# A change to a kernel

A Trainium2 kernel in raw Bass. Each change is traced through the code before it is run; then its result is given, and at the end why.

## The inputs

From the reference program:

~~~python
kernel_name = 'mk_seq_preln_d1_jaxref_r4_8f208d'
~~~

The reference program's inputs, by name, type and shape:

~~~text
L0_attn_x: float32 [2, 2048, 256]
L0_attn_W: float32 [256, 1024]
L0_attn_b: float32 [1024]
L0_attn_input_bias: float32 [256]
L0_attn_scale: float32 [256]
L0_ffn_ln_gamma: float32 [256]
L0_ffn_ln_beta: float32 [256]
L0_ffn_fc1_q: int32 [256, 1024]
L0_ffn_fc1_scales: float32 [2, 1024]
L0_ffn_fc1_bias: float32 [1024]
L0_ffn_fc2_q: int32 [1024, 256]
L0_ffn_fc2_scales: float32 [8, 256]
L0_ffn_fc2_bias: float32 [256]
~~~

## The kernel

This version passes the check below. Parts that the changes do not touch are left out, as marked.

~~~python
from contextlib import ExitStack
import concourse.bass as bass
from concourse import mybir
F32 = mybir.dt.float32
F32R = mybir.dt.float32r
I32 = mybir.dt.int32
ALU = mybir.AluOpType
ACT = mybir.ActivationFunctionType
P = 128
SEQS, STEPS, D = 2, 2048, 256
GATES, F = 4 * D, 1024
T = 512
TT = T // P
CHUNKS = SEQS * STEPS // T
KD = D // P
KF = F // P
GJ = GATES // P
CAP = 10.0
EPS_N, EPS_RMS, EPS_LN = 1e-6, 1e-8, 1e-5
ZERO_POINT = 128.0
GATE_ORDER = [0, 1, 2, 3, 6, 7, 4, 5]
I_TILES, F_TILES, Z_TILES, O_TILES = (0, 1), (2, 3), (4, 5), (6, 7)
COL_B, COL_IB, COL_GAMMA, COL_BETA, COL_B1 = 0, GJ, GJ + KD, GJ + 2 * KD, GJ + 3 * KD
COLS = COL_B1 + KF
XBUFS = 5
YBUFS = 4
TINY = 2.0 ** -60
IDLE_PASSES = 16
def at(c, per, k):
    return per * c + k
def exists(c):
    return 0 <= c < CHUNKS
def layer(nc, x, w_gates, cols, scale_row, fc1_q, fc1_scale_cols, fc2_q, fc2_scales, b2_row, out):
    x_view = x.rearrange("s (c t p) d -> s c p t d", t=TT, p=P)
    out_view = out.rearrange("s (c t p) d -> s c p t d", t=TT, p=P)
    with ExitStack() as ctx:
        def sb(name, shape, dt=F32):
            return ctx.enter_context(nc.sbuf_tensor(name, shape, dt))
        def ps(name, shape):
            return ctx.enter_context(nc.psum_tensor(name, shape, F32))
        def sem(name):
            return ctx.enter_context(nc.semaphore(name))
# ... lines 43 to 51 left out
        s1 = sb("s1", [P, KD, KF])
        tiny = sb("tiny", [P, KF])
        unit = sb("unit", [P, KF])
        per_unit = sb("per_unit", [P, KF])
        ratio = sb("ratio", [P, KF])
        share = sb("share", [P, KF])
# ... lines 58 to 75 left out
        y_hi = sb("y_hi", [P, KF, T], F32R)
        y_lo = sb("y_lo", [P, KF, T], F32R)
# ... lines 78 to 101 left out
        def z_bank(u):
            return z_ps[:, u].rearrange("p n d -> p (n d)")
        def gate_bank(c, j):
            if c == 1 and j in Z_TILES:
                return z_bank(j - Z_TILES[0])
            if c == 3 and j < 4:
                return mm_ps[:, 2 + j % 2]
            return mm_ps[:, (j + 2) % 4 if c == 2 or (c == 1 and j in O_TILES) else j % 4]
        def fc1_bank(c, j):
            if c == 0 and j in (4, 5):
                return z_bank(j - 4)
            return mm_ps[:, j % 4 if c > 0 else j % 6]
        def fc2_out(c, n):
            if c == CHUNKS - 1 and n == TT - 1:
                return mm_ps[:, 0, 0:D]
            return z_ps[:, n // 2, n % 2]
        def xt(c):
            return [y_hi[:, 0:KD], y_lo[:, 0:KD]] if c == 1 else [xt_hi[:], xt_lo[:]]
        ident_ready, half_ready, zeros_ready = sem("ident_ready"), sem("half_ready"), sem("zeros_ready")
        wg_in = [sem(f"wg_in{k}") for k in range(KD)]
        q1_in, q2_in, s1_in, s2_in, col_in, row_in, b2_in = (sem(n) for n in (
            "q1_in", "q2_in", "s1_in", "s2_in", "col_in", "row_in", "b2_in"))
        bias_ready, b2_halved, carry_zeroed = sem("bias_ready"), sem("b2_halved"), sem("carry_zeroed")
        wg_split_hi, wg_split_lo = sem("wg_split_hi"), sem("wg_split_lo")
        w1_scaled, w1_rounded, w1_ready = sem("w1_scaled"), sem("w1_rounded"), sem("w1_ready")
        unit_step, ratio_step, share_ready = sem("unit_step"), sem("ratio_step"), sem("share_ready")
        ratio_spread, share_spread, share_out = sem("ratio_spread"), sem("share_spread"), sem("share_out")
        w2_scaled, w2_rounded, w2_ready = (sem(n) for n in ("w2_scaled", "w2_rounded", "w2_ready"))
        w1_negated, w2_negated = sem("w1_negated"), sem("w2_negated")
        beta_w1, b1_ready = sem("beta_w1"), sem("b1_ready")
        x_half_landed = sem("x_half_landed")
        x_landed = [sem(f"x_landed{b}") for b in range(XBUFS)]
        out_landed = [sem(f"out_landed{u}") for u in range(2)]
        ln1_stat, ln1_r, xn_done = sem("ln1_stat"), sem("ln1_r"), sem("xn_done")
        xt_ready, xt_hi_done, xt_lo_done = sem("xt_ready"), sem("xt_hi_done"), sem("xt_lo_done")
        pre_done, gate_done = sem("pre_done"), sem("gate_done")
        i_ready, iz_ready = sem("i_ready"), sem("iz_ready")
        max_done, den_done, num_done, carried = (sem(n) for n in ("max_done", "den_done", "num_done", "carried"))
        denom_ready, recip_done = sem("denom_ready"), sem("recip_done")
        oc_ready = sem("oc_ready")
        newton_done, h_done, ht_ready = sem("newton_done"), sem("h_done"), sem("ht_ready")
        sq_done, ms_ready, rrms_ready = sem("sq_done"), sem("ms_ready"), sem("rrms_ready")
        hs_done, x1_done = sem("hs_done"), sem("x1_done")
        ln2_stat, ln2_r, g_done = sem("ln2_stat"), sem("ln2_r"), sem("g_done")
        base_r, base_done, biased = sem("base_r"), sem("base_done"), sem("biased")
        gt_ready, gt_hi_done, gt_lo_done = sem("gt_ready"), sem("gt_hi_done"), sem("gt_lo_done")
        fc1_done, silu_done = sem("fc1_done"), sem("silu_done")
        y_hi_done, y_lo_done = sem("y_hi_done"), sem("y_lo_done")
        fc2_done, final_done = sem("fc2_done"), sem("final_done")
        block = ctx.enter_context(nc.Block())
        @block.sync
        def _(sp):
            def load_x(c):
                if c >= XBUFS:
                    for u in range(2):
                        sp.wait_ge(out_landed[u], at(c - XBUFS, 16, 16))
                sp.dma_start(rows[:, c % XBUFS], x_view[c % SEQS, c // SEQS]).then_inc(x_landed[c % XBUFS], 16)
            sp.dma_start(rows[:, 0, 0:2], x_view[0, 0, :, 0:2]).then_inc(x_half_landed, 16)
            sp.dma_start(wg_raw[:, 0], w_gates[0:P, :]).then_inc(wg_in[0], 16)
            sp.dma_start(col[:], cols).then_inc(col_in, 16)
            load_x(1)
            load_x(2)
            sp.dma_start(q1[:], fc1_q.rearrange("(k p) f -> p k f", p=P)).then_inc(q1_in, 16)
            sp.dma_start(scale_bc[:], scale_row.partition_broadcast(P)).then_inc(row_in, 16)
            sp.dma_start(q2[:], fc2_q.rearrange("(k p) f -> p k f", p=P)).then_inc(q2_in, 16)
            sp.wait_ge(wg_split_lo, KD)
            sp.dma_start(s2, fc2_scales.partition_broadcast(P)).then_inc(s2_in, 16)
            sp.dma_start(b2_bc[:], b2_row.partition_broadcast(P)).then_inc(b2_in, 16)
            load_x(3)
            load_x(4)
            for c in range(CHUNKS):
                for u in range(2 if c < CHUNKS - 1 else 1):
                    sp.wait_ge(final_done, at(c, 2, u + 1))
                    sp.dma_start(out_view[c % SEQS, c // SEQS, :, 2 * u:2 * u + 2],
                                 rows[:, c % XBUFS, 2 * u:2 * u + 2]).then_inc(out_landed[u], 16)
                if exists(c + XBUFS):
                    load_x(c + XBUFS)
            c = CHUNKS - 1
            for n in range(2, TT):
                sp.wait_ge(final_done, at(c, 2, n))
                sp.dma_start(out_view[c % SEQS, c // SEQS, :, n], rows[:, c % XBUFS, n]).then_inc(out_landed[1], 16)
            sp.wait_ge(out_landed[0], 16 * CHUNKS)
            sp.wait_ge(out_landed[1], 16 * (CHUNKS + 1))
        @block.tensor
        def _(pe):
            def three_passes(dst, w_pair, w_at, a_pair, a_at, start, stop):
                (wh, wl), (ah, al) = w_pair, a_pair
                pe.matmul(dst, wh[w_at], ah[a_at], start=start, stop=False)
                pe.matmul(dst, wh[w_at], al[a_at], start=False, stop=False)
                return pe.matmul(dst, wl[w_at], ah[a_at], start=False, stop=stop)
            def gates(c, tiles):
                x_hi, x_lo = xt(c)
                for j in tiles:
# ... lines 195 to 202 left out
                    elif c == 3 and j < 4:
                        pe.wait_ge(silu_done, at(0, 8, j + 1))
                    elif c == 3 and j < 6:
                        pe.wait_ge(silu_done, at(0, 8, j + 3))
                    elif j >= 4:
                        pe.wait_ge(gate_done, at(c, 8, j - 3))
                    elif c >= 3:
                        pe.wait_ge(silu_done, at(c - 3, 8, j + 5))
                    elif c == 2 and j < 2:
                        pe.wait_ge(gate_done, at(1, 8, j + 3))
# ... lines 213 to 247 left out
            def fc1(c, tiles):
                for j in tiles:
                    if c == 0 and j in (4, 5):
                        pe.wait_ge(b1_ready, 2)
                    elif c == 0 and j >= 6:
                        pe.wait_ge(silu_done, at(0, 8, j - 5))
                    elif c == 0 and j < 2:
                        pe.wait_ge(gate_done, at(2, 8, j + 7))
                    elif c == 0:
                        pe.wait_ge(gate_done, at(3, 8, j - 1))
                    elif j >= 4:
                        pe.wait_ge(silu_done, at(c, 8, j - 3))
                    elif exists(c + 2):
                        pe.wait_ge(gate_done, at(c + 2, 8, j + 5))
                    else:
                        pe.wait_ge(silu_done, at(c - 1, 8, j + 5))
                    dst = fc1_bank(c, j)
                    f = slice(j * P, j * P + P)
# ... lines 266 to 277 left out
            def fc2(c, tiles):
                for n in tiles:
                    u = n // 2
                    if n % 2 == 0:
                        if c >= 1:
                            pe.wait_ge(final_done, at(c - 1, 2, u + 1))
                        elif n == 0:
                            pe.wait_ge(silu_done, at(0, 8, 6))
                            pe.wait_ge(w2_ready, 16)
                    for k in range(KF):
                        if n == 0:
                            pe.wait_ge(y_lo_done, at(c, 8, k + 1))
                        ins = three_passes(fc2_out(c, n), (y_hi, y_lo), (slice(None), k, slice(n * P, n * P + P)),
                                           (w2_hi, w2_lo), (slice(None), k), k == 0, k == KF - 1)
                    if n % 2 or (c == CHUNKS - 1 and n == 2):
                        ins.then_inc(fc2_done, 1)
            def fc2_both(c, half):
                for k in range(KF):
                    for u in range(2):
                        if half == 0 and k == 0:
                            pe.wait_ge(final_done, at(c - 1, 2, u + 1))
                        if half == 0 and u == 0:
                            pe.wait_ge(y_lo_done, at(c, 8, k + 1))
                        n = 2 * u + half
                        ins = three_passes(z_ps[:, u, half], (y_hi, y_lo), (slice(None), k, slice(n * P, n * P + P)),
                                           (w2_hi, w2_lo), (slice(None), k), k == 0, k == KF - 1)
                        if half and k == KF - 1:
                            ins.then_inc(fc2_done, 1)
            def x_turned(c):
                pe.wait_ge(xn_done, at(c, 4, 4))
                for k in range(KD):
                    if c in (1, 2):
                        pe.wait_ge(xt_lo_done, at(c - 1, 2, k + 1))
                    elif c == 3:
                        pe.wait_ge(hs_done, at(0, 4, 2 * k + 2))
                    elif c > 3:
                        pe.wait_ge(gt_lo_done, at(c - 3, 2, k + 1))
                    for n in range(TT):
                        ins = pe.transpose(t_ps[:, k, n * P:(n + 1) * P], xn[:, n, k * P:(k + 1) * P], ident[:])
                    ins.then_inc(xt_ready, 1)
            def g_turned(c):
                pe.wait_ge(g_done, at(c, 4, 4))
                for k in range(KD):
                    if c == 0:
                        pe.wait_ge(xt_lo_done, at(3, 2, k + 1))
                    else:
                        pe.wait_ge(hs_done, at(c, 4, 2 * k + 2))
                    for n in range(TT):
                        ins = pe.transpose(t_ps[:, k, n * P:(n + 1) * P], g[:, n, k * P:(k + 1) * P], ident[:])
                    ins.then_inc(gt_ready, 1)
# ... lines 328 to 340 left out
            def shifted_bias():
                pe.wait_ge(w1_scaled, KD)
                pe.wait_ge(gate_done, at(1, 8, 6))
                for j in range(KF):
                    for k in range(KD):
                        f = slice(j * P, (j + 1) * P)
                        ins = pe.matmul(z_ps[:, 0, 0, j:j + 1], w1_f[:, f] if k else w1_hi[:, 0, f].bitcast(F32),
                                        col[:, COL_BETA + k:COL_BETA + k + 1], start=(k == 0), stop=(k == KD - 1))
                ins.then_inc(beta_w1, 1)
            def idle_passes(count):
                for _ in range(count):
                    pe.matmul(mm_ps[:, 3], gt_hi[:, 0, 0:P], gt_hi[:, 0], start=True, stop=True)
            def spread(of, bank):
                for j in range(KF):
                    ins = pe.transpose(bank(j // 4)[:, j % 4 * P:j % 4 * P + P], of[:, j:j + 1].to_broadcast([P, P]),
                                       ident[:])
                return ins
            pe.wait_ge(zeros_ready, 1)
            idle_passes(IDLE_PASSES)
            pe.wait_ge(ident_ready, 2)
            pe.wait_ge(ratio_step, 2)
            spread(ratio, z_bank).then_inc(ratio_spread, 1)
            for n in range(TT):
                pe.wait_ge(xn_done, n + 1)
                for k in range(KD):
                    ins = pe.transpose(t_ps[:, k, n * P:(n + 1) * P], xn[:, n, k * P:(k + 1) * P], ident[:])
                    if n == TT - 1:
                        ins.then_inc(xt_ready, 1)
            pe.wait_ge(share_ready, 1)
            spread(share, lambda u: mm_ps[:, 2 + u]).then_inc(share_spread, 1)
            first_two_gates()
            gates(0, range(2, 5))
# ... lines 373 to 422 left out
        def _(act):
            def capped(c):
                return xn[:].rearrange("p t d -> p (t d)").rearrange("p (k m) -> p k m", m=T) if c == 3 else rec[c % 2][:, 1]
# ... lines 426 to 441 left out
            def exp_i(c):
                act.wait_ge(gate_done, at(c, 8, 2))
                act.activation(rec[c % 2][:, 1], capped(c), ACT.Exp, scale=CAP).then_inc(i_ready, 1)
            def reciprocal(c):
                r = rec[c % 2][:, 1]
                act.wait_ge(denom_ready, at(c, 1, 1))
                act.activation(r, rec[c % 2][:, 0], ACT.Ln).then_inc(recip_done, 1)
                act.wait_ge(recip_done, at(c, 2, 1))
                act.activation(r, r, ACT.Exp, scale=-1.0).then_inc(recip_done, 1)
            def x_normalised(c, tiles=range(TT)):
                act.wait_ge(ln1_r, at(c, 2, 2))
                act.wait_ge(xt_ready, at(c - 1, 2, 2))
                if c == 4:
                    act.wait_ge(i_ready, at(3, 1, 1))
                for n in tiles:
                    act.activation(xn[:, n], rows[:, c % XBUFS, n], ACT.Identity, bias=nr1[:, c % 2, n:n + 1],
                                   scale=r1[:, c % 2, n:n + 1]).then_inc(xn_done, 1)
            def x_high(c):
                if c == 2:
                    act.wait_ge(pre_done, at(0, 8, 8))
                elif c >= 3:
                    act.wait_ge(pre_done, at(c - 1, 8, 8))
                for k in range(KD):
                    act.wait_ge(xt_ready, at(c, 2, k + 1))
                    act.activation(xt(c)[0][:, k], t_ps[:, k], ACT.Copy).then_inc(xt_hi_done, 1)
            def g_high(c):
                for k in range(KD):
                    act.wait_ge(gt_ready, at(c, 2, k + 1))
                    act.activation(gt_hi[:, k], t_ps[:, k], ACT.Copy,
                                   scale=col[:, COL_GAMMA + k:COL_GAMMA + k + 1]).then_inc(gt_hi_done, 1)
            def square_sums(c):
                for n in range(TT):
                    if n % 2 == 0:
                        act.wait_ge(ht_ready, at(c, 2, n // 2 + 1))
                    act.activation(g[:, n], t_ps[:, n // 2, n % 2 * D:n % 2 * D + D], ACT.Square,
                                   accum_out=sumsq[:, c % 2, n:n + 1]).then_inc(sq_done, 1)
            def g_normalised(c):
                act.wait_ge(ln2_r, at(c, 2, 2))
                for n in range(TT):
                    act.activation(g[:, n], rows[:, c % XBUFS, n], ACT.Identity, bias=nr2[:, 1, n:n + 1],
                                   scale=r2[:, 1, n:n + 1]).then_inc(g_done, 1)
            def silu_alone(c, tiles):
                for j in tiles:
                    act.wait_ge(fc1_done, at(c, 8, j + 1))
                    if c >= 1 or j >= YBUFS:
                        act.wait_ge(y_lo_done, at(c, 8, j + 1 - YBUFS))
                    act.activation(y[:, j % YBUFS], fc1_bank(c, j), ACT.Silu, bias=b1_all[:, j:j + 1],
                                   scale=unit[:, j:j + 1]).then_inc(silu_done, 1)
            def silu(c, tiles):
                for j in tiles:
                    act.wait_ge(fc1_done, at(c, 8, j + 1))
                    if c >= 1 or j >= YBUFS:
                        act.wait_ge(y_lo_done, at(c, 8, j + 1 - YBUFS))
                    act.activation(y[:, j % YBUFS], fc1_bank(c, j), ACT.Silu, bias=b1_all[:, j:j + 1],
                                   scale=unit[:, j:j + 1]).then_inc(silu_done, 1)
                    act.wait_ge(silu_done, at(c, 8, j + 1))
                    act.activation(y_hi[:, j], y[:, j % YBUFS], ACT.Copy).then_inc(y_hi_done, 1)
            act.dma_start(rows[:, 0, 2:TT], x_view[0, 0, :, 2:TT]).then_inc(x_landed[0], 16)
            act.dma_start(wg_raw[:, 1], w_gates[P:2 * P, :]).then_inc(wg_in[1], 16)
            act.dma_start(s1[:], fc1_scale_cols).then_inc(s1_in, 16)
            act.preload_act_table_set("sigmoid_and_others")
            for k in range(KD):
                act.wait_ge(wg_in[k], 16)
                act.activation(wg_hi[:, k], wg_raw[:, k], ACT.Copy).then_inc(wg_split_hi, 1)
            x_high(0)
            act.wait_ge(share_spread, 1)
            for u in range(2):
                act.activation(share_bc[:, u * T:(u + 1) * T], mm_ps[:, 2 + u], ACT.Copy).then_inc(share_out, 1)
            act.wait_ge(bias_ready, 3)
            gates(0, I_TILES)
            act.preload_act_table_set("natural_log_exp_and_others")
            exp_i(0)
            act.preload_act_table_set("sigmoid_and_others")
            gates(0, F_TILES)
            x_high(1)
            gates(0, range(4, 7))
            act.wait_ge(w1_scaled, 1)
            act.activation(w1_hi[:, 1], w1_f, ACT.Copy).then_inc(w1_rounded, 1)
# ... lines 520 to 547 left out
            act.wait_ge(b1_ready, 2)
            silu(0, range(0, 4))
            silu_alone(0, range(4, KF))
            square_sums(1)
            act.preload_act_table_set("sigmoid_and_others")
# ... lines 553 to 559 left out
            act.preload_act_table_set("silu_and_others")
            silu(1, range(0, 2))
            x_high(4)
            silu(1, range(2, 5))
            square_sums(2)
            silu(1, range(5, KF))
            act.preload_act_table_set("sigmoid_and_others")
            for t in range(4, CHUNKS - 1):
                if t == 4:
                    gates(t, range(GJ))
# ... lines 570 to 573 left out
                    exp_i(t)
                else:
                    gates(t, range(0, 7))
                    x_normalised(t + 1)
# ... lines 578 to 583 left out
                x_high(t + 1)
                silu(t - 2, range(0, 2))
                square_sums(t - 1)
                silu(t - 2, range(2, KF))
                act.preload_act_table_set("sigmoid_and_others")
            gates(7, range(0, 6))
            act.preload_act_table_set("natural_log_exp_and_others")
            reciprocal(6)
            exp_i(7)
            act.preload_act_table_set("sigmoid_and_others")
            gates(7, range(6, GJ))
            g_high(5)
            act.preload_act_table_set("silu_and_others")
            square_sums(6)
            silu(5, range(KF))
            g_normalised(6)
            act.preload_act_table_set("natural_log_exp_and_others")
            reciprocal(7)
            g_high(6)
            act.preload_act_table_set("silu_and_others")
            silu(6, range(0, 2))
            square_sums(7)
            silu(6, range(2, KF))
            g_high(7)
            silu(7, range(KF))
        @block.vector
        def _(dve):
            def ln1_sums(c):
                b = c % XBUFS
                if c == 0:
                    dve.wait_ge(x_half_landed, 16)
                else:
                    dve.wait_ge(x_landed[b], at(c // XBUFS, 16, 16))
                for n in range(TT):
                    if c == 0 and n == 2:
                        dve.wait_ge(x_landed[0], 16)
                    dve.bn_stats(bn1[:, n], rows[:, b, n]).then_inc(ln1_stat, 1)
            def ln1_means(c):
                s = c % 2
                dve.wait_ge(ln1_stat, at(c, 10, TT))
                for n in range(TT):
                    dve.bn_aggr(mv1[:, n], bn1[:, n]).then_inc(ln1_stat, 1)
                dve.wait_ge(ln1_stat, at(c, 10, 2 * TT))
                if c >= 2:
                    dve.wait_ge(ln1_r, at(c - 2, 2, 2))
                dve.tensor_scalar(ve1[:, s], mv1[:, :, 1], EPS_LN, None, ALU.add).then_inc(ln1_stat, 1)
                dve.tensor_scalar(nm1[:, s], mv1[:, :, 0], -1.0, None, ALU.mult).then_inc(ln1_stat, 1)
            def ln1(c):
                ln1_sums(c)
                ln1_means(c)
            def x_normalised(c):
                dve.wait_ge(ln1_r, at(c, 2, 2))
                if c >= 1:
                    dve.wait_ge(xt_ready, at(c - 1, 2, 2))
                for n in range(TT):
                    dve.tensor_scalar(xn[:, n], rows[:, c % XBUFS, n], r1[:, c % 2, n:n + 1], nr1[:, c % 2, n:n + 1],
                                      ALU.mult, ALU.add).then_inc(xn_done, 1)
            def x_low(c):
                for k in range(KD):
                    dve.wait_ge(xt_hi_done, at(c, 2, k + 1))
                    dve.tensor_tensor(xt(c)[1][:, k], t_ps[:, k], xt(c)[0][:, k].bitcast(F32), ALU.subtract
                                      ).then_inc(xt_lo_done, 1)
            def g_low(c):
                for k in range(KD):
                    dve.wait_ge(gt_hi_done, at(c, 2, k + 1))
                    dve.scalar_tensor_tensor(out=gt_lo[:, k], in0=t_ps[:, k],
                                             scalar=col[:, COL_GAMMA + k:COL_GAMMA + k + 1],
                                             in1=gt_hi[:, k].bitcast(F32), op0=ALU.mult, op1=ALU.subtract
                                             ).then_inc(gt_lo_done, 1)
            def maximum(c, blocks):
                s = c % 2
                dve.wait_ge(i_ready, at(c, 1, 1))
                dve.wait_ge(gate_done, at(c, 8, 4))
                if c >= 2:
                    dve.wait_ge(ht_ready, at(c - 2, 2, 2))
                    dve.wait_ge(carried, at(c - 2, 2, 2))
                else:
                    dve.wait_ge(carry_zeroed, 2)
                for k in blocks:
                    dve.tensor_tensor_scan(rec[s][:, 0, k], f_gate[:, s, k], rec[s][:, 1, k], carry[:, s, 0, k:k + 1],
                                           ALU.mult, ALU.max).then_inc(max_done, 1)
            def denominators(c, blocks):
                s = c % 2
                dve.wait_ge(iz_ready, at(c, 1, 1))
                for k in blocks:
                    dve.tensor_tensor_scan(rec[s][:, 1, k], f_gate[:, s, k], rec[s][:, 1, k], carry[:, s, 1, k:k + 1],
                                           ALU.mult, ALU.add).then_inc(den_done, 1)
            def divisor(c):
                s = c % 2
                dve.wait_ge(max_done, at(c, 2, 2))
                dve.wait_ge(den_done, at(c, 2, 2))
                dve.tensor_copy(carry[:, s, 0:2], rec[s][:, 0:2, :, T - 1]).then_inc(carried, 1)
                dve.wait_ge(carried, at(c, 2, 1))
                dve.scalar_tensor_tensor(out=rec[s][:, 0], in0=rec[s][:, 0], scalar=EPS_N, in1=rec[s][:, 1],
                                         op0=ALU.mult, op1=ALU.add).then_inc(denom_ready, 1)
            def numerators(c, blocks=range(KD)):
                s = c % 2
                for k in blocks:
                    dve.tensor_tensor_scan(rec[s][:, 2, k], f_gate[:, s, k], rec[s][:, 2, k], carry[:, s, 2, k:k + 1],
                                           ALU.mult, ALU.add).then_inc(num_done, 1)
                if blocks[-1] < KD - 1:
                    return
                dve.wait_ge(num_done, at(c, 2, 2))
                dve.tensor_copy(carry[:, s, 2], rec[s][:, 2, :, T - 1]).then_inc(carried, 1)
            def input_times_z(c):
                r = rec[c % 2]
                dve.wait_ge(i_ready, at(c, 1, 1))
                dve.wait_ge(gate_done, at(c, 8, 6))
                dve.tensor_tensor(r[:, 2], r[:, 2], r[:, 1], ALU.mult).then_inc(iz_ready, 1)
            def o_times_c(c):
                oc = rec[c % 2][:, 2]
                dve.wait_ge(carried, at(c, 2, 2))
                dve.wait_ge(gate_done, at(c, 8, 8))
                dve.tensor_tensor(oc, oc, o_gate[:, c % 2], ALU.mult).then_inc(oc_ready, 1)
            def newton(c):
                d = rec[c % 2][:, 0]
                dve.wait_ge(recip_done, at(c, 2, 2))
                dve.tensor_tensor(d, d, rec[c % 2][:, 1], ALU.mult).then_inc(newton_done, 1)
            def refined(c):
                v = rec[c % 2][:, 1]
                dve.wait_ge(newton_done, at(c, 2, 1))
                dve.scalar_tensor_tensor(out=v, in0=rec[c % 2][:, 0], scalar=2.0, in1=v, op0=ALU.subtract,
                                         op1=ALU.mult, reverse0=True).then_inc(newton_done, 1)
            def h(c):
                dve.wait_ge(newton_done, at(c, 2, 2))
                dve.wait_ge(oc_ready, at(c, 1, 1))
                dve.tensor_tensor(rec[c % 2][:, 0], rec[c % 2][:, 1], rec[c % 2][:, 2], ALU.mult).then_inc(h_done, 1)
            def mean_square(c):
                dve.wait_ge(sq_done, at(c, 4, 4))
                dve.tensor_scalar(meansq[:, c % 2], sumsq[:, c % 2], 1.0 / D, EPS_RMS, ALU.mult, ALU.add
                                  ).then_inc(ms_ready, 1)
            def h_scaled(c):
                dve.wait_ge(rrms_ready, at(c, 1, 1))
                for n in range(TT):
                    dve.scalar_tensor_tensor(out=g[:, n], in0=t_ps[:, n // 2, n % 2 * D:n % 2 * D + D],
                                             scalar=rrms[:, c % 2, n:n + 1], in1=scale_bc[:],
                                             op0=ALU.mult, op1=ALU.mult).then_inc(hs_done, 1)
            def residual(c):
                b = c % XBUFS
                dve.wait_ge(hs_done, at(c, 4, 4))
                dve.wait_ge(xn_done, at(c, 4, 4))
                dve.tensor_tensor(rows[:, b], rows[:, b], g[:], ALU.add).then_inc(x1_done, 1)
            def ln2_sums(c):
                dve.wait_ge(x1_done, at(c, 1, 1))
                for n in range(TT):
                    dve.bn_stats(bn2[:, n], rows[:, c % XBUFS, n]).then_inc(ln2_stat, 1)
            def ln2(c):
                s = c % 2
                dve.wait_ge(ln2_stat, at(c, 11, TT))
                for n in range(TT):
                    dve.bn_aggr(mv2[:, n], bn2[:, n]).then_inc(ln2_stat, 1)
                dve.wait_ge(ln2_stat, at(c, 11, 2 * TT))
                if c >= 2:
                    dve.wait_ge(base_r, at(c - 2, 3, 3))
                dve.tensor_scalar(ve2[:, s, 1], mv2[:, :, 1], 1.0 + EPS_LN, EPS_LN * EPS_LN, ALU.mult, ALU.add
                                  ).then_inc(ln2_stat, 1)
                dve.tensor_scalar(nm2[:, s], mv2[:, :, 0], -1.0, None, ALU.mult).then_inc(ln2_stat, 1)
                dve.tensor_scalar(ve2[:, s, 0], mv2[:, :, 1], EPS_LN, None, ALU.add).then_inc(ln2_stat, 1)
            def y_low(c, tiles):
                for j in tiles:
                    dve.wait_ge(y_hi_done, at(c, 8, j + 1))
                    dve.tensor_tensor(y_lo[:, j], y[:, j % YBUFS], y_hi[:, j].bitcast(F32), ALU.subtract
                                      ).then_inc(y_lo_done, 1)
            def y_high(c, j):
                dve.wait_ge(silu_done, at(c, 8, j + 1))
                dve.tensor_copy(y_hi[:, j], y[:, j % YBUFS]).then_inc(y_hi_done, 1)
            def base_bias(c):
                b = c % XBUFS
                dve.wait_ge(b2_halved, 1)
                dve.wait_ge(base_done, at(c, 4, 4))
                dve.tensor_tensor(rows[:, b], rows[:, b], b2_bc[:].unsqueeze(1).to_broadcast([P, TT, D]), ALU.add
                                  ).then_inc(biased, 1)
            def last_final(n):
                b = (CHUNKS - 1) % XBUFS
                dve.wait_ge(fc2_done, at(CHUNKS - 1, 2, n))
                dve.wait_ge(biased, CHUNKS)
                dve.scalar_tensor_tensor(out=rows[:, b, n], in0=fc2_out(CHUNKS - 1, n), scalar=0.5, in1=rows[:, b, n],
                                         op0=ALU.mult, op1=ALU.add).then_inc(final_done, 1)
            def final(c, u):
                b = c % XBUFS
                dve.wait_ge(fc2_done, at(c, 2, u + 1))
                dve.wait_ge(biased, c + 1)
                dve.scalar_tensor_tensor(out=rows[:, b, 2 * u:2 * u + 2], in0=z_ps[:, u], scalar=0.5,
                                         in1=rows[:, b, 2 * u:2 * u + 2], op0=ALU.mult, op1=ALU.add
                                         ).then_inc(final_done, 1)
            dve.memset(gt_hi[:, 0].bitcast(F32), 0.0).then_inc(zeros_ready, 1)
            dve.memset(minus_half[:], -0.5).then_inc(half_ready, 1)
            dve.memset(carry[:, :, 0], 1.0).then_inc(carry_zeroed, 1)
            dve.memset(carry[:, :, 1:3], 0.0).then_inc(carry_zeroed, 1)
            ln1(0)
            dve.wait_ge(unit_step, 3)
            dve.reciprocal(per_unit[:], unit[:]).then_inc(ratio_step, 1)
            dve.wait_ge(ratio_step, 1)
            dve.tensor_tensor(ratio[:], s1[:, 1], per_unit[:], ALU.mult).then_inc(ratio_step, 1)
            x_normalised(0)
            for k in range(KD):
                dve.wait_ge(wg_split_hi, k + 1)
                dve.tensor_tensor(wg_lo[:, k], wg_raw[:, k], wg_hi[:, k].bitcast(F32), ALU.subtract
                                  ).then_inc(wg_split_lo, 1)
            x_low(0)
            dve.wait_ge(col_in, 16)
            dve.scalar_tensor_tensor(out=gate_bias[:, 0:2], in0=col[:, 0:2], scalar=1.0,
                                     in1=col[:, COL_IB:COL_IB + KD], op0=ALU.mult, op1=ALU.add).then_inc(bias_ready, 1)
            dve.tensor_scalar(gate_bias[:, 2:4], col[:, 2:4], -1.0, None, ALU.mult)
            dve.tensor_copy(gate_bias[:, 4:6], col[:, 6:8])
            dve.tensor_copy(gate_bias[:, 6:8], col[:, 4:6]).then_inc(bias_ready, 1)
            dve.wait_ge(bias_ready, 2)
            dve.tensor_scalar(gate_bias[:, 0:2], gate_bias[:, 0:2], 1.0 / CAP, None, ALU.mult).then_inc(bias_ready, 1)
            ln1(1)
            ln1(2)
            x_normalised(1)
            dve.wait_ge(q1_in, 16)
            dve.wait_ge(ratio_spread, 1)
            dve.scalar_tensor_tensor(out=w1_f, in0=q1[:, 1], scalar=-ZERO_POINT,
                                     in1=z_ps[:].rearrange("p u n d -> p (u n d)"),
                                     op0=ALU.add, op1=ALU.mult).then_inc(w1_scaled, 1)
            dve.wait_ge(share_out, 2)
            dve.scalar_tensor_tensor(out=w1_hi[:, 0], in0=q1[:, 0], scalar=-ZERO_POINT, in1=share_bc[:],
                                     op0=ALU.add, op1=ALU.mult).then_inc(w1_scaled, 1)
            maximum(0, range(KD))
            x_low(1)
            denominators(0, range(KD))
            divisor(0)
            numerators(0)
            newton(0)
            refined(0)
            x_low(2)
            o_times_c(0)
# ... lines 812 to 816 left out
            h_scaled(0)
            residual(0)
            ln2_sums(0)
            ln2(0)
            ln1_means(4)
# ... lines 822 to 824 left out
            dve.scalar_tensor_tensor(out=w2_f, in0=q2[:], scalar=-ZERO_POINT, in1=s2,
                                     op0=ALU.add, op1=ALU.mult).then_inc(w2_scaled, 1)
            maximum(1, range(KD))
            dve.wait_ge(beta_w1, 1)
            dve.tensor_tensor(b1_all[:], z_ps[:, 0, 0, 0:KF], unit[:], ALU.mult).then_inc(b1_ready, 1)
            dve.wait_ge(b1_ready, 1)
            dve.tensor_tensor(b1_all[:], b1_all[:], col[:, COL_B1:COL_B1 + KF], ALU.add).then_inc(b1_ready, 1)
            denominators(1, range(0, 1))
            g_low(0)
# ... lines 834 to 855 left out
            numerators(2, range(0, 1))
            g_low(1)
            numerators(2, range(1, KD))
            newton(2)
            o_times_c(2)
            refined(2)
            y_low(1, range(0, 1))
            h(2)
            y_low(1, range(1, 2))
            x_low(4)
            base_bias(0)
            y_low(1, range(2, 3))
            mean_square(2)
            y_low(1, range(3, 4))
            final(0, 0)
            h_scaled(2)
            y_low(1, range(4, 5))
            residual(2)
            y_low(1, range(5, 6))
            final(0, 1)
            ln2_sums(2)
            y_low(1, range(6, 7))
            ln2(2)
            y_low(1, range(7, KF))
            maximum(3, range(KD))
            for t in range(4, CHUNKS - 1):
                if t == 4:
# ... lines 883 to 886 left out
                    o_times_c(t - 1)
                    g_low(t - 2)
                    newton(t - 1)
                    refined(t - 1)
                    h(t - 1)
                    x_low(t + 1)
                    base_bias(t - 3)
                    final(t - 3, 0)
                    y_low(t - 2, range(0, 1))
                    input_times_z(t)
                    y_low(t - 2, range(1, 2))
                else:
                    y_low(t - 3, range(6, KF))
                    ln1(t + 1)
                    if t == 5:
                        maximum(t - 1, range(KD))
                    denominators(t - 1, range(KD))
                    divisor(t - 1)
                    numerators(t - 1)
                    o_times_c(t - 1)
                    base_bias(t - 3)
                    newton(t - 1)
                    refined(t - 1)
                    g_low(t - 2)
                    h(t - 1)
                    final(t - 3, 0)
                    input_times_z(t)
                    x_low(t + 1)
                    maximum(t, range(KD))
                    y_low(t - 2, range(0, 2))
                mean_square(t - 1)
                final(t - 3, 1)
                y_low(t - 2, range(2, 3))
                h_scaled(t - 1)
                y_low(t - 2, range(3, 4))
                residual(t - 1)
                y_low(t - 2, range(4, 5))
                ln2_sums(t - 1)
                y_low(t - 2, range(5, 6))
                ln2(t - 1)
            y_low(4, range(6, KF))
            denominators(6, range(KD))
            divisor(6)
            numerators(6)
            o_times_c(6)
            newton(6)
            refined(6)
            h(6)
            input_times_z(7)
            base_bias(4)
            g_low(5)
            maximum(7, range(KD))
            denominators(7, range(KD))
            final(4, 0)
            mean_square(6)
            divisor(7)
            y_low(5, range(0, 1))
            h_scaled(6)
            y_low(5, range(1, 2))
            final(4, 1)
            residual(6)
            y_low(5, range(2, 4))
            ln2_sums(6)
            y_low(5, range(4, 5))
            ln2(6)
            y_low(5, range(5, KF))
            numerators(7)
            base_bias(5)
            o_times_c(7)
            newton(7)
            g_low(6)
            refined(7)
            h(7)
            final(5, 0)
            final(5, 1)
            y_low(6, range(0, 1))
            base_bias(6)
            y_low(6, range(1, 2))
            mean_square(7)
            y_low(6, range(2, 3))
            h_scaled(7)
            y_low(6, range(3, 4))
            residual(7)
            y_low(6, range(4, 5))
            ln2_sums(7)
            ln2(7)
            y_low(6, range(5, KF))
            g_low(7)
            final(6, 0)
            final(6, 1)
            base_bias(7)
            y_low(7, range(KF))
            final(7, 0)
            last_final(2)
            last_final(3)
        @block.gpsimd
        def _(pool):
            def negated(lo, hi, done):
                pool.tensor_scalar(lo, hi.bitcast(F32), -1.0, 0.0, ALU.mult, ALU.add).then_inc(done, 1)
            def whole_added(lo, whole, done, ready):
                pool.wait_ge(done, 1)
                pool.dma_start(lo, whole, accum_op=ALU.add).then_inc(ready, 16)
            def ln1_root(c):
                s = c % 2
                pool.wait_ge(ln1_stat, at(c, 10, 10))
                if c >= 2:
                    pool.wait_ge(xn_done, at(c - 2, 4, 4))
                pool.tensor_tensor(r1[:, s], ve1[:, s], minus_half[:], ALU.pow).then_inc(ln1_r, 1)
                pool.wait_ge(ln1_r, at(c, 2, 1))
                pool.tensor_tensor(nr1[:, s], nm1[:, s], r1[:, s], ALU.mult).then_inc(ln1_r, 1)
            def input_times_z(c):
                r = rec[c % 2]
                pool.wait_ge(i_ready, at(c, 1, 1))
                pool.wait_ge(gate_done, at(c, 8, 6))
                pool.tensor_tensor(r[:, 2], r[:, 2], r[:, 1], ALU.mult).then_inc(iz_ready, 1)
            def rms_root(c):
                pool.wait_ge(ms_ready, at(c, 1, 1))
                pool.tensor_tensor(rrms[:, c % 2], meansq[:, c % 2], minus_half[:], ALU.pow).then_inc(rrms_ready, 1)
            def ln2_root(c):
                s = c % 2
                pool.wait_ge(ln2_stat, at(c, 11, 11))
                if c >= 1:
                    pool.wait_ge(g_done, at(c - 1, 4, 4))
                pool.tensor_tensor(r2[:, 1], ve2[:, s, 1], minus_half[:], ALU.pow).then_inc(ln2_r, 1)
                pool.wait_ge(ln2_r, at(c, 2, 1))
                pool.tensor_tensor(nr2[:, 1], nm2[:, s], r2[:, 1], ALU.mult).then_inc(ln2_r, 1)
            def g_normalised(c):
                pool.wait_ge(ln2_r, at(c, 2, 2))
                for n in range(TT):
                    pool.tensor_scalar(g[:, n], rows[:, c % XBUFS, n], r2[:, 1, n:n + 1], nr2[:, 1, n:n + 1],
                                       ALU.mult, ALU.add).then_inc(g_done, 1)
            def base(c):
                s, b = c % 2, c % XBUFS
                pool.wait_ge(ln2_stat, at(c, 11, 11))
                if c >= 1:
                    pool.wait_ge(base_done, at(c - 1, 4, 4))
                pool.tensor_tensor(r2[:, 0], ve2[:, s, 0], minus_half[:], ALU.pow).then_inc(base_r, 1)
                pool.wait_ge(base_r, at(c, 3, 1))
                pool.tensor_tensor(nr2[:, 0], nm2[:, s], r2[:, 0], ALU.mult).then_inc(base_r, 1)
                pool.tensor_scalar(up2[:], r2[:, 0], 1.0, None, ALU.add).then_inc(base_r, 1)
                pool.wait_ge(base_r, at(c, 3, 3))
                pool.wait_ge(g_done, at(c, 4, 4))
                for n in range(TT):
                    pool.tensor_scalar(rows[:, b, n], rows[:, b, n], up2[:, n:n + 1], nr2[:, 0, n:n + 1],
                                       ALU.mult, ALU.add).then_inc(base_done, 1)
            pool.memset(ident[:], 0.0).then_inc(ident_ready, 1)
            pool.wait_ge(ident_ready, 1)
            pool.affine_select(out=ident[:], in_=ident[:], compare_op=ALU.not_equal, fill=1.0, base=0,
                               pattern=[[-1, P]], channel_multiplier=1).then_inc(ident_ready, 1)
            pool.wait_ge(s1_in, 16)
            pool.tensor_tensor(tiny[:], s1[:, 0], s1[:, 0], ALU.mult).then_inc(unit_step, 1)
            pool.wait_ge(unit_step, 1)
            pool.tensor_scalar(tiny[:], tiny[:], TINY * TINY, 2.0 * TINY, ALU.is_lt, ALU.mult).then_inc(unit_step, 1)
            pool.wait_ge(unit_step, 2)
            pool.tensor_tensor(unit[:], s1[:, 0], tiny[:], ALU.add).then_inc(unit_step, 1)
            pool.wait_ge(half_ready, 1)
            ln1_root(0)
            pool.wait_ge(ratio_step, 1)
            pool.tensor_tensor(share[:], tiny[:], per_unit[:], ALU.mult).then_inc(unit_step, 1)
            pool.wait_ge(unit_step, 4)
            pool.tensor_scalar(share[:], share[:], -1.0, 1.0, ALU.mult, ALU.add).then_inc(share_ready, 1)
            ln1_root(1)
            ln1_root(2)
            input_times_z(0)
            pool.wait_ge(b2_in, 16)
            pool.tensor_scalar(b2_bc[:], b2_bc[:], 0.5, 0.0, ALU.mult, ALU.add).then_inc(b2_halved, 1)
            pool.wait_ge(w1_rounded, 1)
            pool.wait_ge(h_done, at(0, 1, 1))
            negated(w1_lo[:], w1_hi[:, 1], w1_negated)
            ln1_root(3)
            rms_root(0)
            whole_added(w1_lo[:], w1_f, w1_negated, w1_ready)
            pool.wait_ge(x1_done, at(0, 1, 1))
            input_times_z(1)
            ln2_root(0)
            ln1_root(4)
            pool.wait_ge(w2_rounded, 2)
            negated(w2_lo[:], w2_hi[:], w2_negated)
            whole_added(w2_lo[:], w2_f, w2_negated, w2_ready)
            rms_root(1)
            ln2_root(1)
            base(0)
            pool.wait_ge(h_done, at(2, 1, 1))
            input_times_z(3)
            rms_root(2)
            ln2_root(2)
            g_normalised(2)
            for t in range(4, CHUNKS - 1):
                ln1_root(t + 1)
                base(t - 3)
                rms_root(t - 1)
                ln2_root(t - 1)
                g_normalised(t - 1)
            base(4)
            base(5)
            rms_root(6)
            ln2_root(6)
            base(6)
            rms_root(7)
            ln2_root(7)
            g_normalised(7)
            base(7)
def kernel(L0_attn_x, L0_attn_W, L0_attn_b, L0_attn_input_bias, L0_attn_scale, L0_ffn_ln_gamma, L0_ffn_ln_beta,
           L0_ffn_fc1_q, L0_ffn_fc1_scales, L0_ffn_fc1_bias, L0_ffn_fc2_q, L0_ffn_fc2_scales, L0_ffn_fc2_bias):
    import numpy as np
    import concourse.bacc as bacc
    from concourse.bass_utils import run_bass_kernel_spmd
    def by_partition(v):
        return np.asarray(v).reshape(-1, P).T
    arrays = {
        "x": np.asarray(L0_attn_x),
        "w_gates": np.asarray(L0_attn_W),
        "cols": np.ascontiguousarray(np.concatenate([by_partition(v) for v in (
            L0_attn_b, L0_attn_input_bias, L0_ffn_ln_gamma, L0_ffn_ln_beta, L0_ffn_fc1_bias)], axis=1)),
        "scale_row": np.asarray(L0_attn_scale),
        "fc1_q": np.asarray(L0_ffn_fc1_q),
        "fc1_scale_cols": np.ascontiguousarray(np.stack([by_partition(v) for v in np.asarray(L0_ffn_fc1_scales)],
                                                        axis=1)),
        "fc2_q": np.asarray(L0_ffn_fc2_q),
# ... lines 1106 to 1109 left out
    args = [nc.dram_tensor(n, a.shape, mybir.dt.from_np(a.dtype), kind="ExternalInput").ap() for n, a in arrays.items()]
    out = nc.dram_tensor("out", (SEQS, STEPS, D), F32, kind="ExternalOutput").ap()
# ... lines 1112 to 1115 left out
~~~

## The check

Each version is built for the chip and then run in the instruction-level simulator with its race detector on. The run must end, and the outputs must be finite and agree with the reference within bounds. A version can fail by a data race, a semaphore race, a deadlock, NaN or inf, wrong values, a read of memory that it has not written, or a refusal by the build. The simulator fills memory that was never written with NaN and refuses most reads of bytes that still belong to an earlier tile. The race detector takes semaphore waits and drains, with what follows from them, as order. Queue order serves between TensorE's matmuls and transposes, except in the row-tile case below; on another engine it does not order a compute instruction's write after an earlier compute instruction's read, whatever the distance. It also counts as data races, when nothing orders them, two engines on one PSUM bank and 32-partition quadrant, reads included; two matmuls from different row tiles of one tiling mode into one bank and quadrant; and two Pool instructions in which different Q7 cores both read or both write the same 16 partitions, the cores being counted from each operand's start partition. A wait on an engine's compute instruction covers its earlier compute instructions. Most reads of SBUF or PSUM bytes last written under another tensor's name are refused, padding included.

## Change 1, to the kernel above

~~~diff
--- before.py
+++ after.py
@@ -146,7 +146,7 @@
         base_r, base_done, biased = sem("base_r"), sem("base_done"), sem("biased")
         gt_ready, gt_hi_done, gt_lo_done = sem("gt_ready"), sem("gt_hi_done"), sem("gt_lo_done")
         fc1_done, silu_done = sem("fc1_done"), sem("silu_done")
-        y_hi_done, y_lo_done = sem("y_hi_done"), sem("y_lo_done")
+        y_hi_done, y_lo_done, y_hi_own = sem("y_hi_done"), sem("y_lo_done"), sem("y_hi_own")
         fc2_done, final_done = sem("fc2_done"), sem("final_done")
         block = ctx.enter_context(nc.Block())
         @block.sync
@@ -498,7 +498,6 @@
                     act.activation(y_hi[:, j], y[:, j % YBUFS], ACT.Copy).then_inc(y_hi_done, 1)
             act.dma_start(rows[:, 0, 2:TT], x_view[0, 0, :, 2:TT]).then_inc(x_landed[0], 16)
             act.dma_start(wg_raw[:, 1], w_gates[P:2 * P, :]).then_inc(wg_in[1], 16)
-            act.dma_start(s1[:], fc1_scale_cols).then_inc(s1_in, 16)
             act.preload_act_table_set("sigmoid_and_others")
             for k in range(KD):
                 act.wait_ge(wg_in[k], 16)
@@ -603,9 +602,12 @@
             act.preload_act_table_set("silu_and_others")
             silu(6, range(0, 2))
             square_sums(7)
-            silu(6, range(2, KF))
+            silu(6, range(2, 6))
+            silu_alone(6, range(6, KF))
             g_high(7)
-            silu(7, range(KF))
+            for j in range(0, KF, 2):
+                silu(7, range(j, j + 1))
+                silu_alone(7, range(j + 1, j + 2))
         @block.vector
         def _(dve):
             def ln1_sums(c):
@@ -747,6 +749,16 @@
             def y_high(c, j):
                 dve.wait_ge(silu_done, at(c, 8, j + 1))
                 dve.tensor_copy(y_hi[:, j], y[:, j % YBUFS]).then_inc(y_hi_done, 1)
+            def y_split_last(j):
+                c = CHUNKS - 1
+                if j % 2:
+                    dve.wait_ge(silu_done, at(c, 8, j + 1))
+                    dve.tensor_copy(y_hi[:, j], y[:, j % YBUFS]).then_inc(y_hi_own, 1)
+                    dve.wait_ge(y_hi_own, (j + 1) // 2)
+                else:
+                    dve.wait_ge(y_hi_done, at(c, 8, j // 2 + 1))
+                dve.tensor_tensor(y_lo[:, j], y[:, j % YBUFS], y_hi[:, j].bitcast(F32), ALU.subtract
+                                  ).then_inc(y_lo_done, 1)
             def base_bias(c):
                 b = c % XBUFS
                 dve.wait_ge(b2_halved, 1)
@@ -771,10 +783,19 @@
             dve.memset(carry[:, :, 0], 1.0).then_inc(carry_zeroed, 1)
             dve.memset(carry[:, :, 1:3], 0.0).then_inc(carry_zeroed, 1)
             ln1(0)
+            dve.wait_ge(s1_in, 16)
+            dve.tensor_tensor(tiny[:], s1[:, 0], s1[:, 0], ALU.mult).then_inc(unit_step, 1)
+            dve.wait_ge(unit_step, 1)
+            dve.tensor_scalar(tiny[:], tiny[:], TINY * TINY, 2.0 * TINY, ALU.is_lt, ALU.mult).then_inc(unit_step, 1)
+            dve.wait_ge(unit_step, 2)
+            dve.tensor_tensor(unit[:], s1[:, 0], tiny[:], ALU.add).then_inc(unit_step, 1)
             dve.wait_ge(unit_step, 3)
             dve.reciprocal(per_unit[:], unit[:]).then_inc(ratio_step, 1)
             dve.wait_ge(ratio_step, 1)
             dve.tensor_tensor(ratio[:], s1[:, 1], per_unit[:], ALU.mult).then_inc(ratio_step, 1)
+            dve.tensor_tensor(share[:], tiny[:], per_unit[:], ALU.mult).then_inc(unit_step, 1)
+            dve.wait_ge(unit_step, 4)
+            dve.tensor_scalar(share[:], share[:], -1.0, 1.0, ALU.mult, ALU.add).then_inc(share_ready, 1)
             x_normalised(0)
             for k in range(KD):
                 dve.wait_ge(wg_split_hi, k + 1)
@@ -904,11 +925,11 @@
                     divisor(t - 1)
                     numerators(t - 1)
                     o_times_c(t - 1)
-                    base_bias(t - 3)
                     newton(t - 1)
                     refined(t - 1)
                     g_low(t - 2)
                     h(t - 1)
+                    base_bias(t - 3)
                     final(t - 3, 0)
                     input_times_z(t)
                     x_low(t + 1)
@@ -933,9 +954,9 @@
             refined(6)
             h(6)
             input_times_z(7)
+            maximum(7, range(KD))
+            g_low(5)
             base_bias(4)
-            g_low(5)
-            maximum(7, range(KD))
             denominators(7, range(KD))
             final(4, 0)
             mean_square(6)
@@ -943,39 +964,42 @@
             y_low(5, range(0, 1))
             h_scaled(6)
             y_low(5, range(1, 2))
-            final(4, 1)
             residual(6)
             y_low(5, range(2, 4))
             ln2_sums(6)
             y_low(5, range(4, 5))
             ln2(6)
+            final(4, 1)
             y_low(5, range(5, KF))
             numerators(7)
-            base_bias(5)
             o_times_c(7)
             newton(7)
+            refined(7)
             g_low(6)
-            refined(7)
             h(7)
+            base_bias(5)
             final(5, 0)
             final(5, 1)
-            y_low(6, range(0, 1))
-            base_bias(6)
-            y_low(6, range(1, 2))
+            y_low(6, range(0, 2))
             mean_square(7)
             y_low(6, range(2, 3))
             h_scaled(7)
+            residual(7)
             y_low(6, range(3, 4))
-            residual(7)
+            ln2_sums(7)
             y_low(6, range(4, 5))
-            ln2_sums(7)
             ln2(7)
-            y_low(6, range(5, KF))
+            y_low(6, range(5, 6))
+            for j in range(6, KF):
+                y_high(6, j)
+                y_low(6, range(j, j + 1))
+            base_bias(6)
             g_low(7)
             final(6, 0)
             final(6, 1)
             base_bias(7)
-            y_low(7, range(KF))
+            for j in range(KF):
+                y_split_last(j)
             final(7, 0)
             last_final(2)
             last_final(3)
@@ -1029,22 +1053,13 @@
                 for n in range(TT):
                     pool.tensor_scalar(rows[:, b, n], rows[:, b, n], up2[:, n:n + 1], nr2[:, 0, n:n + 1],
                                        ALU.mult, ALU.add).then_inc(base_done, 1)
+            pool.dma_start(s1[:], fc1_scale_cols).then_inc(s1_in, 16)
             pool.memset(ident[:], 0.0).then_inc(ident_ready, 1)
             pool.wait_ge(ident_ready, 1)
             pool.affine_select(out=ident[:], in_=ident[:], compare_op=ALU.not_equal, fill=1.0, base=0,
                                pattern=[[-1, P]], channel_multiplier=1).then_inc(ident_ready, 1)
-            pool.wait_ge(s1_in, 16)
-            pool.tensor_tensor(tiny[:], s1[:, 0], s1[:, 0], ALU.mult).then_inc(unit_step, 1)
-            pool.wait_ge(unit_step, 1)
-            pool.tensor_scalar(tiny[:], tiny[:], TINY * TINY, 2.0 * TINY, ALU.is_lt, ALU.mult).then_inc(unit_step, 1)
-            pool.wait_ge(unit_step, 2)
-            pool.tensor_tensor(unit[:], s1[:, 0], tiny[:], ALU.add).then_inc(unit_step, 1)
             pool.wait_ge(half_ready, 1)
             ln1_root(0)
-            pool.wait_ge(ratio_step, 1)
-            pool.tensor_tensor(share[:], tiny[:], per_unit[:], ALU.mult).then_inc(unit_step, 1)
-            pool.wait_ge(unit_step, 4)
-            pool.tensor_scalar(share[:], share[:], -1.0, 1.0, ALU.mult, ALU.add).then_inc(share_ready, 1)
             ln1_root(1)
             ln1_root(2)
             input_times_z(0)
@@ -1078,9 +1093,9 @@
                 ln2_root(t - 1)
                 g_normalised(t - 1)
             base(4)
-            base(5)
             rms_root(6)
             ln2_root(6)
+            base(5)
             base(6)
             rms_root(7)
             ln2_root(7)
~~~

### Trace

1. The hunks, in order.
 - New semaphore `y_hi_own`.
 - ACT no longer issues the `s1` DMA.
 - ACT tail: `silu_alone(6, 6..7)`. Chunk 7 alternates `silu` on even j and `silu_alone` on odd j.
 - New DVE `y_split_last`, touching y, `y_hi`, `y_lo`, `y_hi_done`, `y_hi_own`.
 - DVE start: the tiny/unit/share chain with `s1_in`, `unit_step`, `share_ready`.
 - DVE loop: `base_bias(t-3)` goes behind `h(t-1)`.
 - DVE tail: `maximum(7)`, `g_low(5)`, `base_bias(4..6)`, `final(4, 1)`, `refined(7)`, `residual(7)`, `ln2_sums(7)` move; `y_high(6, 6..7)` is added.
 - Pool: `s1` DMA first; the tiny/unit/share block and its waits go; `base(5)` goes behind `ln2_root(6)`.

2. Startup data. Does every read of s1, tiny and per_unit have a wait? DVE waits `s1_in` 16 and squares into tiny, `unit_step` 1. It waits 1 for the compare, reaching 2; waits 2 for `unit`, reaching 3; waits 3 for `reciprocal`. `ratio` follows `wait_ge(ratio_step, 1)`, and `share` comes after that same wait, so per_unit is complete; tiny was complete at the wait for 2. The share product makes `unit_step` 4, waited before the in-place rewrite. All four increments now come from DVE, and each value has one source. PE reads ratio behind `ratio_step` 2 and share behind `share_ready` 1.

3. The removed Pool block took waits on `s1_in`, `unit_step` and `ratio_step` with it. Does any later Pool instruction need them? `ln1_root(0)` reads `ve1`, `nm1` and `minus_half`, behind `ln1_stat` 10 and `half_ready`. No printed Pool line reads s1 or unit. ACT reads unit in `silu(0, ...)` after `b1_ready` 2, a DVE increment long after unit. The DMA on the Pool queue copies fp32 to fp32, a plain transfer that the Trainium skill's DMA page allows on SWDGE, with a full increment of 16. The DVE operands are fp32 SBUF tiles starting at partition 0, so they are legal.

4. Could startup close a cycle? Pool issues the DMA with no wait, then does ident, `half_ready` and `ln1_stat`. DVE does `ln1(0)` before it waits for `s1_in`; `x_normalised(0)` waits for `ln1_r`, which no longer depends on the unit work. No cycle.

5. Chunk 6 and `y_hi_done`. Chunks 0 to 5 give 48. ACT gives 49 to 54 for j=0..5. DVE passes 54 in `y_low(6, 5)`, then `y_high(6, 6)` gives 55, waited by `y_low(6, 6)`, and j=7 gives 56. Can ACT's next increment, from `silu(7, 0)`, fill 55 first? It needs `fc1_done` 57, whose matmuls read the chunk-7 `gt_lo` that `g_low(7)` writes, and `g_low(7)` stands after both `y_high` calls on DVE. The body of `fc1` that waits is partly left out, but the passing kernel must order that read too. A wait on `gt_lo_done` covers earlier DVE instructions, so the sources cannot swap.

6. Chunk 7 counts. ACT increments at j=0,2,4,6: 57, 58, 59, 60. The even branch waits `at(7, 8, j // 2 + 1)`: 57, 58, 59, 60. Odd j=1,3,5,7 uses `y_hi_own` 1, 2, 3, 4, and `(j + 1) // 2` gives the same. `y_lo_done` still rises in j order to 64. The counts agree.

7. Data hazards in y. `silu_alone(7, 1)` overwrites slot 1 after `y_lo_done` 54, which is `y_low(6, 5)`. `silu(7, 2)` needs 55, `y_low(6, 6)`, and this also covers the `y_high(6, 6)` copy that reads slot 2. At j=7 the wait is 60, `y_low(7, 3)`, behind its copy from slot 3.

8. Is the DVE overwrite of `y_hi[:, 7]` in chunk 7 ordered after DVE's own read in `y_low(6, 7)`? Queue order does not serve there. `silu_done` 64 comes from ACT after `y_lo_done` 60, which lies past 56, that read's increment. For j=1, `silu_done` 58 follows `y_lo_done` 54, past 50. PE reads of old `y_hi` from fc2(6) are covered by `final(6, 1)`, which waited for `fc2_done` 14 before any `y_split_last`. For `y_high(6, 6)`, `final(5, 1)` waited for 12. ACT's even writes keep the `fc1_done` wait they had, with unchanged PE order.

9. Does fc2(7) see each `y_hi`? PE waits for `y_lo_done` 57+k. Even k carries ACT's copy through DVE's `y_hi_done` wait, odd k through `y_hi_own`. Bank 0, which `fc2_out(7, 3)` reuses, was last read by `silu(7, 4)`, behind `y_lo_done` 61. Closed.

10. `final(4, 1)` later: can PE stop on `final_done` 10 with DVE work behind it? Before it DVE needs `square_sums(6)`, `rrms_ready` 7 and y_hi of chunk 5 up to j=4. fc2(5) cannot finish its n=0 work before `y_lo_done` 48, hence not before fc1(5) and, through ACT's `square_sums(6)` before `silu(5, ...)`, not before h_turned(6). Those must precede fc2(5) in the PE queue of the running kernel. z_ps bank u=1 is rewritten only after `final_done` 10.

11. Pool order: base(4), rms_root(6), ln2_root(6), base(5). DVE's `ln2(6)` needs `base_r` 15, from base(4). `ln2_root(6)` needs `ln2_stat` 77 and `g_done` 24, from Pool's g_normalised(5). base(5) reads ve2 slot 1, which `ln2(7)` overwrites only after `base_r` 18. `base_bias(5)` stands after `ln2(6)`, as before, so base(5) can be reached. base(6) waits for `g_done` 28 from ACT, which needs `silu(5)` and no later DVE work than y_low(5).

12. Remaining moves. `maximum(7)` ahead of `g_low(5)` needs i_ready and gate_done values that `input_times_z(7)` largely established. `g_low(6)` behind `refined(7)` waits for ACT's `g_high(6)`, after `reciprocal(7)`, already needed by newton(7). Each `base_bias(c)` still precedes its `final(c, ...)`, so `biased` keeps its sequence. `base_bias(6)` after the y loop needs only base(6). y_low(6, 0..1) before mean_square(7) matches ACT's silu(6, 0..1) before square_sums(7).

13. Weighing: no certain fault appears. The riskiest new access is the mixed-source `y_hi_done` with DVE's writes of `y_hi[:, 6:8]`; `wait_ge(y_hi_done, 54)` and the chain `g_low(7)` to `fc1_done` 57 close it. The residual doubt is the left-out PE order. The forecast is a pass.

Verdict before the run: it passes the check (chance of passing: 88 in 100).

### Result

The version passed the check. It also gave the right result on a Trainium2 chip.

## Why change 1 passed

A near version failed with a semaphore race:

~~~text
SemaphoreRace: Activation (I-2857) increments semaphore 177:y_hi_done from 58 to 59 and is not ordered after DVE (I-3737)'s wait for it >= 58, which can be met by DVE (I-3735) (incremented it to 58) and also by this update: on hardware the wait may pass after either.
~~~

From that version to this one:

~~~diff
--- before.py
+++ after.py
@@ -147,5 +147,5 @@
         gt_ready, gt_hi_done, gt_lo_done = sem("gt_ready"), sem("gt_hi_done"), sem("gt_lo_done")
         fc1_done, silu_done = sem("fc1_done"), sem("silu_done")
-        y_hi_done, y_lo_done = sem("y_hi_done"), sem("y_lo_done")
+        y_hi_done, y_lo_done, y_hi_own = sem("y_hi_done"), sem("y_lo_done"), sem("y_hi_own")
         fc2_done, final_done = sem("fc2_done"), sem("final_done")
         block = ctx.enter_context(nc.Block())
@@ -750,4 +750,14 @@
                 dve.wait_ge(silu_done, at(c, 8, j + 1))
                 dve.tensor_copy(y_hi[:, j], y[:, j % YBUFS]).then_inc(y_hi_done, 1)
+            def y_split_last(j):
+                c = CHUNKS - 1
+                if j % 2:
+                    dve.wait_ge(silu_done, at(c, 8, j + 1))
+                    dve.tensor_copy(y_hi[:, j], y[:, j % YBUFS]).then_inc(y_hi_own, 1)
+                    dve.wait_ge(y_hi_own, (j + 1) // 2)
+                else:
+                    dve.wait_ge(y_hi_done, at(c, 8, j // 2 + 1))
+                dve.tensor_tensor(y_lo[:, j], y[:, j % YBUFS], y_hi[:, j].bitcast(F32), ALU.subtract
+                                  ).then_inc(y_lo_done, 1)
             def base_bias(c):
                 b = c % XBUFS
@@ -990,7 +1000,5 @@
             base_bias(7)
             for j in range(KF):
-                if j % 2:
-                    y_high(7, j)
-                y_low(7, range(j, j + 1))
+                y_split_last(j)
             final(7, 0)
             last_final(2)
~~~

The change splits chunk 7's `y_hi` copies between ACT (even j) and DVE (odd j). The weak point is the count each subtraction waits on.

In the near version `y_high(7, j)` also raised `y_hi_done`. DVE's copy for j=1 brought it to 58 and `y_low` waited for 58. ACT's next copy, j=2, waits only for `fc1_done` 59, `y_lo_done` 55 and its own `silu_done` 59. None of these follows DVE's wait or the DVE copy whose increment it counts. ACT's update could therefore supply the 58 while DVE's copy was unfinished. This is the message's pair: Activation (I-2857) against DVE (I-3737) and DVE (I-3735).

Here odd copies do `.then_inc(y_hi_own, 1)` and wait for `(j + 1) // 2`, which is 1, 2, 3, 4. In chunk 7 only ACT raises `y_hi_done`, to 57 through 60, and `at(c, 8, j // 2 + 1)` waits for exactly those. No other engine can meet either wait. The rule is that an increment that could also meet a wait must be ordered after that wait or after the increments that the wait counts.

Chunk 6 still mixes sources. ACT ends at 54, `y_low(6, range(5, 6))` waits for 54, and DVE then adds 55 and 56. Both precede `g_low(7)`. ACT's 57 needs `fc1_done` 57, likely ordered behind `g_low(7)` by a `gt_lo_done` wait in the left-out part of `fc1`.

The trace in hindsight. The forecast was right. Steps 5 and 6 decided it. Step 5 orders the change of source in chunk 6, and step 6 counts 57 to 60 and 1 to 4 on separate semaphores. Recounted, 54, 55 and 56 for chunk 6, `base_r` 15 and 18, `ln2_stat` 77 and `g_done` 24 and 28 all agree.

Step 6 matched counts without asking what a shared semaphore would do in chunk 7, which is what the near run exposed. Step 5 rested on the left-out wait in `fc1`, and step 10 on the left-out PE order. The pass settles both for the checker, and the correct chip result shows that run completed.

To carry over. When a per-tile copy is split alternately between two engines, check for each wait on a shared counter whether the other engine's next increment is ordered after that wait or after the increments that it counts. If it is ordered after neither, matching totals do not help, whereas a separate semaphore per engine with recounted thresholds does.
